# A change to a kernel

A Trainium2 kernel in raw Bass. Each change is traced through the code before it is run; then its result is given, and at the end why.

## The inputs

From the reference program:

~~~python
kernel_name = 'mk_adj_ffn_d1_adj_r2_12a894'
_drawn_inputs = setup_inputs
def setup_inputs(seed: int=0):
    np.random.seed(seed)
    _w = jnp.asarray
    def _rec_inputs():
        import jax
        import jax.numpy as jnp
        _gk = jax.random.key(seed)
        x = -0.0005207 + 1.001 * jax.random.normal(jax.random.fold_in(_gk, 1), (4096, 128), jnp.float32)
        _a = jax.random.bernoulli(jax.random.fold_in(_gk, 2), 0.00195312, (4096, 4096))
        _af = _a.astype(jnp.float32)
        adj = _af
        return (x, adj)
    x, adj = _rec_inputs()
    def _L0_gnn_setup():
        import jax, jax.numpy as jnp
        import numpy as np
        N, M, D = (4096, 4096, 128)
        GAMMA = 0.1
        NEG = -9000000000000000.0
        XAVIER_GAIN = 1.414
        key = jax.random.key(seed)
        k1, k2, k3, k4, k5 = jax.random.split(key, 5)
        input1 = jax.random.normal(k1, (N, D), dtype=jnp.float32)
        input2 = jax.random.normal(k2, (M, D), dtype=jnp.float32)
        adj = (jax.random.uniform(k3, (N, M)) < 0.004).astype(jnp.float32)
        std = XAVIER_GAIN * float(np.sqrt(2.0 / (D + 1)))
        a1 = jax.random.normal(k4, (D, 1), dtype=jnp.float32) * std
        a2 = jax.random.normal(k5, (D, 1), dtype=jnp.float32) * std
        return {'input1': input1, 'input2': input2, 'adj': adj, 'a1': a1, 'a2': a2}
    _L0_gnn_all = _L0_gnn_setup()
    _L0_gnn_in = {k: v for k, v in _L0_gnn_all.items() if k in ('input2', 'a1', 'a2')}
    del _L0_gnn_all
    def _L0_ffn_setup():
        import jax, jax.numpy as jnp
        import numpy as np
        IN_CH = 128
        OUT_CH = 128
        key = jax.random.key(seed)
        kx, kw, kb = jax.random.split(key, 3)
        x = jax.random.normal(kx, (8, 2048, IN_CH), dtype=jnp.float32)
        bound = 1.0 / np.sqrt(IN_CH)
        weight = jax.random.uniform(kw, (OUT_CH, IN_CH), dtype=jnp.float32, minval=-bound, maxval=bound)
        bias = jax.random.uniform(kb, (OUT_CH,), dtype=jnp.float32, minval=-bound, maxval=bound)
        return {'x': x, 'weight': weight, 'bias': bias}
    _L0_ffn_all = _L0_ffn_setup()
    _L0_ffn_in = {k: v for k, v in _L0_ffn_all.items() if k in ('weight', 'bias')}
    del _L0_ffn_all
    return {'x': x, 'adj': adj, 'L0_gnn_input2': _L0_gnn_in['input2'], 'L0_gnn_a1': _L0_gnn_in['a1'], 'L0_gnn_a2': _L0_gnn_in['a2'], 'L0_ffn_weight': _L0_ffn_in['weight'], 'L0_ffn_bias': _L0_ffn_in['bias']}
def setup_inputs(seed=0):
    import zlib
    import numpy as np
    out = dict(_drawn_inputs(seed))
    spreads = {}
    factors = {'L0_ffn_bias': 3.466}
    for name, (base, spread) in spreads.items():
        noise = np.random.default_rng([zlib.crc32(name.encode()), seed]).standard_normal(out[name].shape)
        drawn = base * np.exp(spread * noise) if base else spread * noise
        out[name] = jnp.asarray(drawn.astype(out[name].dtype))
    for name, factor in factors.items():
        out[name] = (out[name] * factor).astype(out[name].dtype)
    return out
~~~

## The kernel

This version passes the check below. Parts that the changes do not touch are left out, as marked.

~~~python
from contextlib import ExitStack
from math import log
import concourse.bass as bass
from concourse import mybir
ALU = mybir.AluOpType
ACT = mybir.ActivationFunctionType
AX = mybir.AxisListType
F32 = mybir.dt.float32
F16 = mybir.dt.float16
I32 = mybir.dt.int32
BF16 = mybir.dt.bfloat16
P = 128
N, M, D = 4096, 4096, 128
TILES = 2
CHUNK = TILES * P
CHUNKS = N // CHUNK
JT = M // P
QUARTERS = 4
QJ = JT // QUARTERS
RJ = 6
RJ0 = 4
WC = D + 1
EPS = 1e-5
SLOPE = 0.2
GAMMA = 0.1
WSCALE = 4096.0
LOSCALE = 2048.0
STEEP = -1e30
TINY = 1e-30
EPI = 7
PRE = 7
S2_RANGE = 17.0
RANGE_AT = CHUNKS - 2
IN2_LIMIT = 65000.0
IN2_FLOOR = 16.0
NEG = 9e15
GEN = 31
def gnn_ffn(nc, x, adj, in2, a1, a2, w_t, bias, s1_rows, out):
    with ExitStack() as ctx:
        def sb(name, shape, dt):
            return ctx.enter_context(nc.sbuf_tensor(name, shape, dt))
        def ps(name, shape, dt):
            return ctx.enter_context(nc.psum_tensor(name, shape, dt))
        def sem(name):
            return ctx.enter_context(nc.semaphore(name))
        stage = sb("stage", [P, QUARTERS, QJ * CHUNK], F32)
        adj_b = [sb(f"adj_b{b}", [P, JT, CHUNK], BF16) for b in range(2)]
# ... lines 48 to 51 left out
        w_y, w_u, w_v = [w[:, :].rearrange("p (t a b) -> p t a b", a=2, b=WC) for w in weights]
# ... lines 53 to 61 left out
        o_buf = [late[:, 3 + b, :] for b in range(2)]
# ... lines 63 to 69 left out
        ident = sb("ident", [P, P], F32)
# ... lines 71 to 82 left out
        x_pre = [sb(f"x_pre{b}", [P, TILES, D], F32) for b in range(2)]
# ... lines 84 to 89 left out
        pre_s1 = [sb(f"pre_s1_{b}", [P, TILES], F32) for b in range(2)]
# ... lines 91 to 93 left out
        s1_bc = [sb(f"s1_bc{b}", [P, CHUNK], F32) for b in range(2)]
# ... lines 95 to 108 left out
        acc_y = [ps(f"acc_y{t}", [P, 512], F32) for t in range(TILES)]
        acc_u = [ps(f"acc_u{t}", [P, 512], F32) for t in range(TILES)]
        acc_v = [ps(f"acc_v{t}", [P, 512], F32) for t in range(TILES)]
        turned = ps("turned", [P, 512], F32)
        small = ps("small", [P, 512], F32)
        xnt_ps = turned[:, 0:CHUNK]
        ffn_ps = small[:, 0:CHUNK]
        outside_ps = small[0:1, CHUNK:CHUNK + 1]
        def as_f32(buf):
            return buf[:, :, :].rearrange("p a b -> p (a b)").bitcast(F32).rearrange(
                "p (q r) -> p q r", q=2)
        halves = [as_f32(plus[0]), as_f32(plus[1])]
        gen_e = [halves[q // 2][:, q % 2, :] for q in range(QUARTERS)]
        halves_m = [as_f32(minus[0]), as_f32(minus[1])]
# ... lines 123 to 132 left out
        ffn_w_landed = sem("ffn_w_landed")
        adj_landed = [sem(f"adj_landed{q}") for q in range(QUARTERS)]
        xpre_landed = [sem(f"xpre_landed{b}") for b in range(2)]
        xres_landed = [sem(f"xres_landed{b}") for b in range(2)]
        out_stored = [sem(f"out_stored{b}") for b in range(2)]
        s1_stored = [sem(f"s1_stored{b}") for b in range(2)]
        s1_landed = [sem(f"s1_landed{b}") for b in range(2)]
        consts_ready = sem("consts_ready")
        ident_zeroed = sem("ident_zeroed")
        waits_apart = sem("waits_apart")
        range_step = sem("range_step")
        range_ops = sem("range_ops")
        outside_summed = sem("outside_summed")
# ... lines 146 to 173 left out
        pre_pool = sem("pre_pool")
        pre_scaled = sem("pre_scaled")
        ac_ready = sem("ac_ready")
        cast_done = sem("cast_done")
        steep_done = sem("steep_done")
        plus_ready = sem("plus_ready")
# ... lines 180 to 184 left out
        y_done = sem("y_done")
        lin_step = sem("lin_step")
        y_left = sem("y_left")
# ... lines 188 to 196 left out
        out_ready = sem("out_ready")
        def cols(tile):
            return slice(tile * P, (tile + 1) * P)
        def run_slots(eng, slot):
            for c in range(4):
                slot(c, c % 2)
            with eng.Fori(2, CHUNKS // 2 - 1) as pair:
                slot(2 * pair, 0)
                slot(2 * pair + 1, 1)
            slot(CHUNKS - 2, 0)
            slot(CHUNKS - 1, 1)
        def landed(n, b):
            return 16 * (n // 2 + 1) if isinstance(n, int) else 8 * (n - b) + 16
        def inner(c):
            return not isinstance(c, int) or c >= 1
        def ahead(c, k):
            return not isinstance(c, int) or c + k < CHUNKS
        def wait_apart(eng, signal, value):
            eng.wait_ge(signal, value)
            eng.sem_inc(waits_apart)
        def range_left(eng):
            eng.wait_ge(outside_ready, 1)
            return eng.value_load(outside[0:1, 0:1], min_val=0, max_val=P)
        block = ctx.enter_context(nc.Block())
        @block.sync
        def _(sp):
            def load_adj(n, q):
                sp.dma_start(stage[:, q, :], adj[n, q]).then_inc(adj_landed[q], 16)
            def store_s1(n, b):
                sp.wait_ge(pre_pool, PRE * n + 3)
                sp.dma_start(s1_rows[n].rearrange("(t p) -> p t", p=P), pre_s1[b][:, :],
                             allow_slow_non_contiguous=True).then_inc(s1_stored[b], 16)
            def spread_s1(n, b):
                sp.wait_ge(s1_stored[b], landed(n, b))
                if not isinstance(n, int) or n >= 2:
                    sp.wait_ge(steep_done, 4 * n - 4)
                    sp.wait_ge(plus_ready, 4 * n - 4)
                sp.dma_start(s1_bc[b][:, :], s1_rows[n].partition_broadcast(P)).then_inc(s1_landed[b], 16)
            sp.dma_start(a2_bc[:, :], a2.partition_broadcast(P)).then_inc(a2_landed, 16)
            sp.dma_start(in2_f[:, 0:QJ, :], in2[:, 0]).then_inc(in2_landed[0], 16)
            sp.dma_start(a1_bc[:, :], a1.partition_broadcast(P)).then_inc(a1_landed, 16)
            for b in range(2):
                sp.dma_start(x_pre[b][:, :, :], x[b]).then_inc(xpre_landed[b], 16)
            for q in range(1, QUARTERS):
                sp.dma_start(in2_f[:, q * QJ:(q + 1) * QJ, :], in2[:, q]).then_inc(in2_landed[q], 16)
            load_adj(0, 0)
            load_adj(0, 1)
            store_s1(0, 0)
            load_adj(0, 2)
            spread_s1(0, 0)
            load_adj(0, 3)
            sp.dma_start(x_res[0][:, :, :], x[0]).then_inc(xres_landed[0], 16)
            sp.dma_start(wt_sb[:, :], w_t).then_inc(ffn_w_landed, 16)
            sp.dma_start(bias_bc[:, :], bias.partition_broadcast(P)).then_inc(ffn_w_landed, 16)
            for q in range(QUARTERS):
                sp.wait_ge(cast_done, q + 1)
                load_adj(1, q)
                if q == 1:
                    store_s1(1, 1)
                if q == 2:
                    spread_s1(1, 1)
            def slot(c, b):
                if ahead(c, 2):
                    sp.wait_ge(pre_scaled, c + 1)
                    sp.dma_start(x_pre[b][:, :, :], x[c + 2]).then_inc(xpre_landed[b], 16)
                if ahead(c, 1):
                    if inner(c):
                        sp.wait_ge(y_left, 2 * c)
                    sp.dma_start(x_res[1 - b][:, :, :], x[c + 1]).then_inc(xres_landed[1 - b], 16)
                if ahead(c, 2):
                    for q in range(QUARTERS):
                        sp.wait_ge(cast_done, 4 * c + 5 + q)
                        load_adj(c + 2, q)
                        if q == 1:
                            store_s1(c + 2, b)
                        if q == 2:
                            spread_s1(c + 2, b)
                if inner(c):
                    sp.wait_ge(out_ready, c)
                    sp.dma_start(out[c - 1], o_buf[1 - b]).then_inc(out_stored[1 - b], 16)
            run_slots(sp, slot)
            last = (CHUNKS - 1) % 2
            sp.wait_ge(out_ready, CHUNKS)
            sp.dma_start(out[CHUNKS - 1], o_buf[last]).then_inc(out_stored[last], 16)
            count = range_left(sp)
            for b in range(2):
                sp.wait_ge(out_stored[b], 16 * CHUNKS // 2)
            with sp.If(count != 0):
                sp.dma_start(gen_in2[:, :, 0:D], in2.rearrange("p q j d -> p (q j) d")).then_inc(gen_weights, 16)
                with sp.Fori(0, CHUNKS) as n:
                    for q in range(QUARTERS):
                        sp.dma_start(stage[:, q, :], adj[n, q]).then_inc(gen_loaded, 16)
                    sp.dma_start(s1_bc[0][:, :], s1_rows[n].partition_broadcast(P)).then_inc(gen_loaded, 16)
                    sp.dma_start(x_res[0][:, :, :], x[n]).then_inc(gen_loaded, 16)
                    sp.wait_ge(gen_step, GEN * n + GEN)
                    sp.dma_start(out[n], o_buf[0]).then_inc(gen_stored, 16)
                    wait_apart(sp, gen_stored, 16 * n + 16)
        @block.gpsimd
        def _(pool):
            nc.gpsimd.memset(ident[:, :], 0.0).then_inc(ident_zeroed, 1)
            nc.gpsimd.memset(ones[:, :], 1.0)
            nc.gpsimd.memset(neg_half[:, :], -0.5)
# ... lines 299 to 301 left out
            def row_sums(n, b):
                wait_apart(pool, pre_moments, TILES * (n + 1))
                nc.gpsimd.tensor_scalar(pre_var[:, :], pre_mv[:, :, 1], EPS, None,
                                        ALU.add).then_inc(pre_pool, 1)
                pool.wait_ge(pre_pool, PRE * n + 1)
                nc.gpsimd.tensor_tensor(pre_rstd[b][:, :], pre_var[:, :], neg_half[:, :],
                                        ALU.pow).then_inc(pre_pool, 1)
                pool.wait_ge(pre_pool, PRE * n + 2)
                pool.wait_ge(pre_scaled, n + 1)
                if not isinstance(n, int) or n >= 2:
                    pool.wait_ge(ac_ready, n - 1)
                    pool.wait_ge(s1_stored[b], landed(n, b) - 16)
                nc.gpsimd.tensor_tensor(pre_s1[b][:, :], pre_dot[b][:, :], pre_rstd[b][:, :],
                                        ALU.mult).then_inc(pre_pool, 1)
            def factors(n, b, first):
                wait_apart(pool, pre_pool, PRE * n + 3)
                if first:
                    pool.wait_ge(g_ready, 1)
                nc.gpsimd.tensor_scalar(pre_h[:, :], pre_s1[b][:, :], g_col[:, 0:1], None,
                                        ALU.add).then_inc(pre_pool, 1)
                wait_apart(pool, pre_pool, PRE * n + 4)
                nc.gpsimd.tensor_scalar(ac_arg[b][:, 0, :], pre_h[:, :], 1.0 - SLOPE, 0.0,
                                        ALU.mult, ALU.min).then_inc(pre_pool, 1)
                nc.gpsimd.tensor_scalar(ac_arg[b][:, 2, :], pre_h[:, :], SLOPE - 1.0, 0.0,
                                        ALU.mult, ALU.min).then_inc(pre_pool, 1)
                wait_apart(pool, pre_pool, PRE * n + 6)
                nc.gpsimd.tensor_scalar(ac_arg[b][:, 1, :], ac_arg[b][:, 0, :], -log(LOSCALE), None,
                                        ALU.add).then_inc(pre_pool, 1)
            def post(n, b):
                wait_apart(pool, post_moments, TILES * (n + 1))
# ... lines 332 to 338 left out
                else:
                    pool.wait_ge(out_ready, n)
                for t in range(TILES):
                    last_add = nc.gpsimd.tensor_tensor(x1_bias[:, t, :], x1[b][:, t, :], bias_bc[:, :], ALU.add)
                last_add.then_inc(x1b_ready, 1)
            def low_y(q):
                qs = slice(q * QJ, (q + 1) * QJ)
                pool.wait_ge(in2_landed[q], 16)
                if q:
                    pool.wait_ge(wy_ready_pool, q)
                nc.gpsimd.tensor_scalar(val[2][:, :, 0:D], in2_f[:, qs, :], WSCALE, 1.0,
                                        ALU.mult, ALU.mult).then_inc(y_val, 1)
                pool.wait_ge(wy_high, q + 1)
                pool.wait_ge(y_val, q + 1)
                nc.gpsimd.tensor_tensor(w_y[:, qs, 1, 0:D], val[2][:, :, 0:D], w_y[:, qs, 0, 0:D],
                                        ALU.subtract).then_inc(wy_ready_pool, 1)
# ... lines 355 to 364 left out
            def low_v(q):
                qs = slice(q * QJ, (q + 1) * QJ)
                v = val_v[q % 2]
                pool.wait_ge(v_high, q + 1)
                nc.gpsimd.tensor_tensor(w_v[:, qs, 1, :], v, w_v[:, qs, 0, :], ALU.subtract).then_inc(v_low, 1)
# ... lines 370 to 386 left out
            low_v(QUARTERS - 1)
            def slot(c, b):
                if inner(c):
                    post(c - 1, 1 - b)
                if ahead(c, 2):
                    row_sums(c + 2, b)
                    factors(c + 2, b, False)
# ... lines 394 to 404 left out
        def _(act):
            def cast(n, q, b):
                act.wait_ge(adj_landed[q], 16 * (n + 1))
                if not isinstance(n, int) or n >= 2:
                    act.wait_ge(y_done, 2 * n - 2)
                    act.wait_ge(minus_ready, 4 * n - 4)
                nc.scalar.activation(adj_b[b][:, q * QJ:(q + 1) * QJ, :], stage[:, q, :], ACT.Copy)\
                    .then_inc(cast_done, 1)
            def sign_tests(n, q, b, tests=RJ):
                h = q % 2
                if q >= 2 or not isinstance(n, int) or n >= 1:
                    act.wait_ge(plus_ready, 4 * n + q - 1)
                for k in range(tests):
                    jt = (q + 1) * QJ - tests + k
                    ins = nc.scalar.activation(steep[:, h, k, :], s1_bc[b][:, :], ACT.Relu,
                                               bias=steep_s2[:, jt:jt + 1], scale=STEEP)
                ins.then_inc(steep_done, 1)
            def exps(n, b):
                act.wait_ge(pre_pool, PRE * (n + 1))
                if not isinstance(n, int) or n >= 2:
                    act.wait_ge(tile_left, 2 * n - 2)
                nc.scalar.activation(ac[b][:, :, :], ac_arg[b][:, :, :], ACT.Exp).then_inc(ac_ready, 1)
            def numerator(n, t, b):
                act.wait_ge(u_done, 2 * n + t + 1)
                act.wait_ge(ac_ready, n + 1)
                nc.scalar.activation(num[t][:, :], acc_u[t][:, 0:WC], ACT.Copy,
                                     scale=ac[b][:, 0, t:t + 1]).then_inc(num_ready, 1)
            def copy_turned(n):
                act.wait_ge(xn_turned, n + 1)
                if inner(n):
                    act.wait_ge(ffn_done, n)
                nc.scalar.activation(xn_t, xnt_ps, ACT.Copy).then_inc(xnt_ready, 1)
            for q in range(QUARTERS):
                act.wait_ge(in2_landed[q], 16)
                nc.scalar.activation(w_y[:, q * QJ:(q + 1) * QJ, 0, 0:D], in2_f[:, q * QJ:(q + 1) * QJ, :],
                                     ACT.Copy, scale=WSCALE).then_inc(wy_high, 1)
            cast(0, 0, 0)
            act.wait_ge(bd_arg_ready, 2)
            nc.scalar.activation(bd[:, :, :], bd_arg[:, :, :], ACT.Exp).then_inc(bd_ready, 1)
            cast(0, 1, 0)
            act.wait_ge(s2_signs, 2)
            def high_u(q):
                act.wait_ge(u_val, 2 * q + 2)
                nc.scalar.activation(w_u[:, q * QJ:(q + 1) * QJ, 0, :], val[q % 2], ACT.Copy,
                                     scale=1.0 / LOSCALE).then_inc(u_high, 1)
            def high_v(q):
                act.wait_ge(v_val, 2 * q + 2)
                nc.scalar.activation(w_v[:, q * QJ:(q + 1) * QJ, 0, :], val_v[q % 2], ACT.Copy).then_inc(v_high, 1)
            high_u(0)
            high_u(1)
            cast(0, 2, 0)
            high_v(0)
            high_u(2)
            act.wait_ge(s1_landed[0], 16)
            sign_tests(0, 0, 0, RJ0)
            cast(0, 3, 0)
            high_v(1)
            high_u(3)
            sign_tests(0, 1, 0, RJ0)
            cast(1, 0, 1)
            high_v(2)
            sign_tests(0, 2, 0, RJ0)
            cast(1, 1, 1)
            high_v(3)
            sign_tests(0, 3, 0, RJ0)
            exps(0, 0)
            cast(1, 2, 1)
            cast(1, 3, 1)
            def slot(c, b):
                def prepare(q):
                    if ahead(c, 1):
                        if q == 0:
                            act.wait_ge(s1_landed[1 - b], landed(c + 1, 1 - b))
                        if isinstance(c, int) and c == 1:
                            if q == 0:
                                cast(2, 0, 0)
                                cast(2, 1, 0)
                        elif inner(c):
                            cast(c + 1, q, 1 - b)
                        sign_tests(c + 1, q, 1 - b)
                order = ["first", "second", 0, 1, 2, 3] if isinstance(c, int) and c == 0 else \
                    [0, "cast", 1, "first", "second", 2, 3] if isinstance(c, int) and c == 1 else \
                    [0, 1, "first", 2, 3, "second"]
                for step in order:
                    if step == "cast":
                        cast(2, 2, 0)
                        cast(2, 3, 0)
                    elif step == "first":
                        numerator(c, 0, b)
                    elif step == "second":
                        numerator(c, 1, b)
                    else:
                        prepare(step)
                    if step == 2 and inner(c):
                        copy_turned(c - 1)
                    if step == 3 and ahead(c, 1):
                        exps(c + 1, 1 - b)
            run_slots(act, slot)
            copy_turned(CHUNKS - 1)
            with act.If(range_left(act) != 0):
                with act.Fori(0, CHUNKS) as n:
                    act.wait_ge(gen_step, GEN * n + 14)
                    for q in range(QUARTERS):
                        ins = nc.scalar.activation(gen_e[q], gen_e[q], ACT.Exp)
                    ins.then_inc(gen_step, 1)
        @block.tensor
        def _(pe):
            def turn(n):
                pe.wait_ge(xn_ready, n + 1)
                if inner(n):
                    pe.wait_ge(xnt_ready, n)
                for t in range(TILES):
                    ins = nc.tensor.transpose(xnt_ps[:, cols(t)], xn[:, t, :], ident[:, :])
                ins.then_inc(xn_turned, 1)
            def linear(n):
                pe.wait_ge(xnt_ready, n + 1)
                if inner(n):
                    pe.wait_ge(out_ready, n)
                if isinstance(n, int) and n == RANGE_AT:
                    pe.wait_ge(range_step, 5)
                    nc.tensor.matmul(outside_ps, range_col[:, 6:7], ones[:, 0:1],
                                     start=True, stop=True).then_inc(outside_summed, 1)
                for t in range(TILES):
                    ins = nc.tensor.matmul(ffn_ps[:, cols(t)], xn_t[:, cols(t)], wt_sb[:, :],
                                           start=True, stop=True)
                ins.then_inc(ffn_done, 1)
            def quarter(acc, left, right, t, q):
                for jt in range(q * QJ, (q + 1) * QJ):
                    ins = nc.tensor.matmul(acc[:, 0:2 * WC], left[:, jt, cols(t)],
                                           right[:, jt, :, :].rearrange("p a b -> p (a b)"),
                                           start=(jt == 0), stop=(jt == JT - 1))
                return ins
            def product(acc, left, right, t, ready, c):
                for q in range(QUARTERS):
                    if t == 0:
                        pe.wait_ge(ready, 4 * c + q + 1)
                    ins = quarter(acc, left, right, t, q)
                return ins
            pe.wait_ge(consts_ready, 1)
            pe.wait_ge(smax_ready, 1)
            nc.tensor.transpose(g_ps[0:1, :], s2_max[:, :], ident[:, :]).then_inc(smax_turned, 1)
            pe.wait_ge(top_ready, 1)
            nc.tensor.matmul(g_bc_ps, ones[0:1, :], top[0:1, :], start=True, stop=True).then_inc(top_spread, 1)
            def y_product(n, b):
                for t in range(TILES):
                    pe.wait_ge(y_left, 2 * n + t - 1)
                    product(acc_y[t], adj_b[b], w_y, t, cast_done, n).then_inc(y_done, 1)
            for q in range(QUARTERS):
                pe.wait_ge(cast_done, q + 1)
                if q < 2:
                    pe.wait_ge(wy_ready_pool, q + 1)
                else:
                    pe.wait_ge(wy_ready_dve, q - 1)
                for t in range(TILES):
                    ins = quarter(acc_y[t], adj_b[0], w_y, t, q)
                    if q == QUARTERS - 1:
                        ins.then_inc(y_done, 1)
            pe.wait_ge(g_ready, 1)
            for q in range(QUARTERS):
                pe.wait_ge(plus_ready, q + 1)
                pe.wait_ge(u_low, q + 1)
                for t in range(TILES):
                    ins = quarter(acc_u[t], plus[0], w_u, t, q)
                    if q == QUARTERS - 1:
# ... lines 569 to 575 left out
            def slot(c, b):
                if isinstance(c, int) and c == 1:
                    pe.wait_ge(tile_left, 2)
                    for q in range(QUARTERS):
                        pe.wait_ge(plus_ready, 4 + q + 1)
                        for t in range(TILES):
                            ins = quarter(acc_u[t], plus[1], w_u, t, q)
                            if q == QUARTERS - 1:
                                ins.then_inc(u_done, 1)
                        pe.wait_ge(minus_ready, 4 + q + 1)
                        for t in range(TILES):
                            ins = quarter(acc_v[t], minus[1], w_v, t, q)
                            if q == QUARTERS - 1:
                                ins.then_inc(tile_done, 1)
                    pe.wait_ge(ffn_w_landed, 32)
                    turn(0)
                elif inner(c):
                    for t in range(TILES):
                        pe.wait_ge(tile_left, 2 * c + t - 1)
                        product(acc_u[t], plus[b], w_u, t, plus_ready, c).then_inc(u_done, 1)
                        if t == 1 and isinstance(c, int) and c == 2:
                            turn(c - 1)
                        product(acc_v[t], minus[b], w_v, t, minus_ready, c).then_inc(tile_done, 1)
                        if t == 0 and not (isinstance(c, int) and c == 2):
                            turn(c - 1)
                    linear(c - 1)
                if ahead(c, 1):
                    y_product(c + 1, 1 - b)
                if isinstance(c, int) and c == 1:
                    linear(0)
            run_slots(pe, slot)
            turn(CHUNKS - 1)
            linear(CHUNKS - 1)
            with pe.If(range_left(pe) != 0):
                pe.wait_ge(gen_ones, 1)
                with pe.Fori(0, CHUNKS) as n:
# ... lines 612 to 616 left out
                    nc.tensor.matmul(small[:, 0:CHUNK], ones[:, :], late[:, 0, :],
                                     start=True, stop=True).then_inc(gen_step, 1)
                    pe.wait_ge(gen_step, GEN * n + 15)
                    for acc, left in ((acc_u, gen_e), (acc_y, [stage[:, q, :] for q in range(QUARTERS)])):
# ... lines 621 to 636 left out
        def _(dve):
            def pre_start(n, b):
                dve.wait_ge(xpre_landed[b], landed(n, b))
                if inner(n):
                    dve.wait_ge(pre_pool, PRE * n)
                for t in range(TILES):
                    nc.vector.bn_stats(pre_st[:, t, :], x_pre[b][:, t, :]).then_inc(pre_stats, 1)
                wait_apart(dve, pre_stats, TILES * (n + 1))
                for t in range(TILES):
                    nc.vector.bn_aggr(pre_mv[:, t, :], pre_st[:, t, :]).then_inc(pre_moments, 1)
                if not inner(n):
                    dve.wait_ge(a1_landed, 16)
                for t in range(TILES):
                    dve.wait_ge(pre_moments, TILES * n + t + 1)
                    ins = nc.vector.scalar_tensor_tensor(
                        out=junk[:, t, :], in0=x_pre[b][:, t, :], scalar=pre_mv[:, t, 0:1], in1=a1_bc[:, :],
                        op0=ALU.subtract, op1=ALU.mult, accum_out=pre_dot[b][:, t:t + 1])
                ins.then_inc(pre_scaled, 1)
            def compare(n, q, b, tests=RJ):
                dve.wait_ge(cast_done, 4 * n + q + 1)
                for jt in range(q * QJ, (q + 1) * QJ - tests):
                    nc.vector.scalar_tensor_tensor(out=plus[b][:, jt, :], in0=s1_bc[b][:, :],
                                                   scalar=neg_s2[:, jt:jt + 1], in1=adj_b[b][:, jt, :],
                                                   op0=ALU.is_gt, op1=ALU.mult)
            def combine(n, q, b, tests=RJ):
                lo, mid, hi = q * QJ, (q + 1) * QJ - tests, (q + 1) * QJ
                dve.wait_ge(steep_done, 4 * n + q + 1)
                nc.vector.tensor_tensor(plus[b][:, mid:hi, :], adj_b[b][:, mid:hi, :], steep[:, q % 2, 0:tests, :],
                                        ALU.is_gt).then_inc(plus_ready, 1)
                dve.wait_ge(plus_ready, 4 * n + q + 1)
                nc.vector.tensor_tensor(minus[b][:, lo:hi, :], adj_b[b][:, lo:hi, :], plus[b][:, lo:hi, :],
                                        ALU.subtract).then_inc(minus_ready, 1)
            def masks(n, q, b):
                compare(n, q, b)
                combine(n, q, b)
            def linear_part(n, t, b):
                g = 2 * n + t
                y_scale = (1.0 - GAMMA) / WSCALE
                if t == 0:
                    dve.wait_ge(xres_landed[b], landed(n, b))
                dve.wait_ge(y_done, g + 1)
                if inner(n):
                    dve.wait_ge(tile_left, g - 1)
                nc.vector.scalar_tensor_tensor(out=lin[t][:, :], in0=acc_y[t][:, 0:D], scalar=y_scale,
                                               in1=x_res[b][:, t, :], op0=ALU.mult,
                                               op1=ALU.add).then_inc(lin_step, 1)
                nc.vector.tensor_scalar(deg[t][:, :], acc_y[t][:, D:WC], GAMMA, None,
                                        ALU.mult).then_inc(lin_step, 1)
                dve.wait_ge(lin_step, 2 * g + 2)
                nc.vector.scalar_tensor_tensor(out=lin2[t][:, :], in0=acc_y[t][:, WC:WC + D], scalar=y_scale,
                                               in1=lin[t][:, :], op0=ALU.mult,
                                               op1=ALU.add).then_inc(y_left, 1)
            def epilogue(n, t, b):
                g = 2 * n + t
                def after(step):
                    dve.wait_ge(epi_step, EPI * g + step)
                dve.wait_ge(num_ready, g + 1)
                nc.vector.scalar_tensor_tensor(out=num2[t][:, :], in0=acc_u[t][:, WC:2 * WC],
# ... lines 695 to 718 left out
            def post_start(n):
                if inner(n):
                    wait_apart(dve, post_pool, 2 * n)
                wait_apart(dve, tile_left, 2 * n + 2)
                for t in range(TILES):
                    nc.vector.bn_aggr(post_mv[:, t, :], post_st[:, t, :]).then_inc(post_moments, 1)
            def post_end(n, b):
                dve.wait_ge(post_pool, 2 * n + 2)
                dve.wait_ge(post_moments, 2 * n + 2)
                if inner(n):
                    dve.wait_ge(xn_turned, n)
                for t in range(TILES):
                    ins = nc.vector.tensor_scalar(xn[:, t, :], x1[b][:, t, :], post_mv[:, t, 0:1],
                                                  post_rstd[:, t:t + 1], ALU.subtract, ALU.mult)
                ins.then_inc(xn_ready, 1)
            def finish(n, b):
                dve.wait_ge(ffn_done, n + 1)
                dve.wait_ge(x1b_ready, n + 1)
                if not isinstance(n, int) or n >= 2:
                    dve.wait_ge(out_stored[b], 16 * (n // 2) if isinstance(n, int) else 8 * (n - b))
                if isinstance(n, int) and n == RANGE_AT:
                    dve.wait_ge(outside_summed, 1)
                    nc.vector.tensor_copy(outside[:, :], outside_ps).then_inc(outside_ready, 1)
                nc.vector.tensor_tensor(o_buf[b], ffn_ps, late[:, 2, :],
                                        ALU.add).then_inc(out_ready, 1)
            def range_check(q):
                nc.vector.tensor_reduce(in2_top[:, q:q + 1], w_y[:, q * QJ:(q + 1) * QJ, 0, 0:D], AX.XY, ALU.max,
                                        apply_absolute_value=True).then_inc(range_step, 1)
                if q < QUARTERS - 1:
                    return
                nc.vector.tensor_scalar(range_col[:, 0:1], g_col[:, 0:1], S2_RANGE, None, ALU.subtract)
                nc.vector.tensor_reduce(range_col[:, 1:2], s2[:, :], AX.X, ALU.min).then_inc(range_ops, 1)
                dve.wait_ge(range_step, QUARTERS)
                nc.vector.tensor_reduce(range_col[:, 2:3], in2_top[:, :], AX.X, ALU.max).then_inc(range_ops, 1)
                dve.wait_ge(range_ops, 2)
                nc.vector.tensor_tensor(range_col[:, 3:4], range_col[:, 1:2], range_col[:, 0:1], ALU.is_ge)
                nc.vector.tensor_scalar(range_col[:, 4:5], range_col[:, 2:3], IN2_LIMIT, None, ALU.is_le)
                nc.vector.tensor_scalar(range_col[:, 5:6], range_col[:, 2:3], IN2_FLOOR, None,
                                        ALU.is_ge).then_inc(range_ops, 1)
                dve.wait_ge(range_ops, 3)
                nc.vector.tensor_tensor(range_col[:, 7:8], range_col[:, 3:4], range_col[:, 4:5],
                                        ALU.mult).then_inc(range_ops, 1)
                dve.wait_ge(range_ops, 4)
                nc.vector.tensor_tensor(range_col[:, 0:1], range_col[:, 7:8], range_col[:, 5:6],
                                        ALU.mult).then_inc(range_ops, 1)
                dve.wait_ge(range_ops, 5)
                nc.vector.tensor_scalar(range_col[:, 6:7], range_col[:, 0:1], 0.0, None,
                                        ALU.is_equal).then_inc(range_step, 1)
# ... lines 767 to 791 left out
            def low_y(q):
                qs = slice(q * QJ, (q + 1) * QJ)
                dve.wait_ge(wy_high, q + 1)
                nc.vector.scalar_tensor_tensor(out=w_y[:, qs, 1, 0:D], in0=in2_f[:, qs, :], scalar=WSCALE,
                                               in1=w_y[:, qs, 0, 0:D], op0=ALU.mult,
                                               op1=ALU.subtract).then_inc(wy_ready_dve, 1)
            def value_u(q):
                qs = slice(q * QJ, (q + 1) * QJ)
                if q >= 2:
                    dve.wait_ge(u_high, q - 1)
                    dve.wait_ge(u_low, q - 1)
                v = val[q % 2]
                nc.vector.scalar_tensor_tensor(
                    out=v[:, :, 0:D], in0=in2_f[:, qs, :], scalar=WSCALE * LOSCALE,
                    in1=bd[:, 0, qs].unsqueeze(2).to_broadcast([P, QJ, D]),
                    op0=ALU.mult, op1=ALU.mult).then_inc(u_val, 1)
                nc.vector.tensor_scalar(v[:, :, D], bd[:, 0, qs], WSCALE * LOSCALE, None,
                                        ALU.mult).then_inc(u_val, 1)
            def low_u(q):
                qs = slice(q * QJ, (q + 1) * QJ)
                dve.wait_ge(u_high, q + 1)
                dve.wait_ge(u_val, 2 * q + 2)
                nc.vector.scalar_tensor_tensor(out=w_u[:, qs, 1, :], in0=w_u[:, qs, 0, :], scalar=-LOSCALE,
                                               in1=val[q % 2], op0=ALU.mult, op1=ALU.add).then_inc(u_low, 1)
            low_y(2)
            dve.wait_ge(bd_ready, 1)
            value_u(0)
            value_u(1)
            pre_start(1, 1)
            dve.wait_ge(s1_landed[0], 16)
            dve.wait_ge(s2_signs, 2)
            low_u(0)
            value_u(2)
            low_y(3)
            low_u(1)
            compare(0, 0, 0, RJ0)
            combine(0, 0, 0, RJ0)
            value_u(3)
            low_u(2)
            compare(0, 1, 0, RJ0)
            combine(0, 1, 0, RJ0)
            low_u(3)
# ... lines 834 to 836 left out
            for t in range(TILES):
                linear_part(0, t, 0)
            def slot(c, b):
                if inner(c):
                    for t in range(TILES):
                        linear_part(c, t, b)
                    post_end(c - 1, 1 - b)
                if ahead(c, 2):
                    pre_start(c + 2, b)
                if isinstance(c, int) and c == CHUNKS - 1:
                    for q in range(QUARTERS):
                        range_check(q)
                if ahead(c, 1):
                    dve.wait_ge(s1_landed[1 - b], landed(c + 1, 1 - b))
                    if not inner(c):
                        dve.wait_ge(v_low, QUARTERS)
                order = ["compare", "first", "second", "combine", 1, 2, 3] if isinstance(c, int) and c == 0 else \
                    [0, 1, "first", 2, 3, "second"]
                for step in order:
                    if step == "first":
                        epilogue(c, 0, b)
                    elif step == "second":
                        epilogue(c, 1, b)
                    elif step == "compare":
                        compare(1, 0, 1)
                    elif step == "combine":
                        combine(1, 0, 1)
                    elif ahead(c, 1):
                        masks(c + 1, step, 1 - b)
                    if step == 3 and inner(c) and ahead(c, 1):
                        finish(c - 1, 1 - b)
                post_start(c)
                if not ahead(c, 1):
                    finish(c - 1, 1 - b)
            run_slots(dve, slot)
            last = CHUNKS - 1
            post_end(last, last % 2)
            finish(last, last % 2)
            with dve.If(range_left(dve) != 0):
                dve.wait_ge(gen_weights, 16)
                nc.vector.memset(gen_in2[:, :, D:WC], 1.0).then_inc(gen_ones, 1)
                with dve.Fori(0, CHUNKS) as n:
                    quarters = range(QUARTERS)
                    def after(step):
                        dve.wait_ge(gen_step, GEN * n + step)
                    dve.wait_ge(gen_loaded, 16 * 6 * n + 16 * 6)
                    for jt in range(JT):
# ... lines 884 to 911 left out
                    nc.vector.tensor_tensor(gen_max[:, 0:2 * CHUNK], gen_max[:, 0:2 * CHUNK],
                                            gen_max[:, 2 * CHUNK:4 * CHUNK], ALU.max).then_inc(gen_step, 1)
                    after(7)
                    nc.vector.tensor_tensor(gen_max[:, 0:CHUNK], gen_max[:, 0:CHUNK],
                                            gen_max[:, CHUNK:2 * CHUNK], ALU.max).then_inc(gen_step, 1)
                    after(9)
                    nc.vector.tensor_reduce(gen_mcol[:, :], turned[:, 0:CHUNK].rearrange("p (t j) -> p t j", j=P),
# ... lines 919 to 923 left out
                    after(12)
                    nc.vector.tensor_copy(s1_bc[1][:, :], small[:, 0:CHUNK]).then_inc(gen_step, 1)
                    after(13)
                    for q in quarters:
# ... lines 928 to 975 left out
def kernel(x, adj, L0_gnn_input2, L0_gnn_a1, L0_gnn_a2, L0_ffn_weight, L0_ffn_bias):
# ... lines 977 to 992 left out
    aps = [nc.dram_tensor(name, a.shape, F32, kind="ExternalInput").ap() for name, a in arrays.items()]
    s1_rows = nc.dram_tensor("s1_rows", (CHUNKS, CHUNK), F32, kind="Internal").ap()
    out = nc.dram_tensor("out", (CHUNKS, P, TILES * D), F32, kind="ExternalOutput").ap()
# ... lines 996 to 999 left out
~~~

## The check

Each version is built for the chip and then run in the instruction-level simulator with its race detector on. The run must end, and the outputs must be finite and agree with the reference within bounds. A version can fail by a data race, a semaphore race, a deadlock, NaN or inf, wrong values, a read of memory that it has not written, or a refusal by the build. The simulator fills memory that was never written with NaN and refuses most reads of bytes that still belong to an earlier tile.

## Change 1, to the kernel above

~~~diff
--- before.py
+++ after.py
@@ -113,6 +113,7 @@
         small = ps("small", [P, 512], F32)
         xnt_ps = turned[:, 0:CHUNK]
         ffn_ps = small[:, 0:CHUNK]
+        spread_ps = small[:, CHUNK:2 * CHUNK]
         outside_ps = small[0:1, CHUNK:CHUNK + 1]
         def as_f32(buf):
             return buf[:, :, :].rearrange("p a b -> p (a b)").bitcast(F32).rearrange(
@@ -136,7 +137,8 @@
         xres_landed = [sem(f"xres_landed{b}") for b in range(2)]
         out_stored = [sem(f"out_stored{b}") for b in range(2)]
         s1_stored = [sem(f"s1_stored{b}") for b in range(2)]
-        s1_landed = [sem(f"s1_landed{b}") for b in range(2)]
+        s1_spread = sem("s1_spread")
+        s1_ready = sem("s1_ready")
         consts_ready = sem("consts_ready")
         ident_zeroed = sem("ident_zeroed")
         waits_apart = sem("waits_apart")
@@ -223,15 +225,8 @@
             def load_adj(n, q):
                 sp.dma_start(stage[:, q, :], adj[n, q]).then_inc(adj_landed[q], 16)
             def store_s1(n, b):
-                sp.wait_ge(pre_pool, PRE * n + 3)
-                sp.dma_start(s1_rows[n].rearrange("(t p) -> p t", p=P), pre_s1[b][:, :],
-                             allow_slow_non_contiguous=True).then_inc(s1_stored[b], 16)
-            def spread_s1(n, b):
-                sp.wait_ge(s1_stored[b], landed(n, b))
-                if not isinstance(n, int) or n >= 2:
-                    sp.wait_ge(steep_done, 4 * n - 4)
-                    sp.wait_ge(plus_ready, 4 * n - 4)
-                sp.dma_start(s1_bc[b][:, :], s1_rows[n].partition_broadcast(P)).then_inc(s1_landed[b], 16)
+                sp.wait_ge(s1_ready, n + 1)
+                sp.dma_start(s1_rows[n:n + 1, :], s1_bc[b][0:1, :]).then_inc(s1_stored[b], 16)
             sp.dma_start(a2_bc[:, :], a2.partition_broadcast(P)).then_inc(a2_landed, 16)
             sp.dma_start(in2_f[:, 0:QJ, :], in2[:, 0]).then_inc(in2_landed[0], 16)
             sp.dma_start(a1_bc[:, :], a1.partition_broadcast(P)).then_inc(a1_landed, 16)
@@ -241,9 +236,7 @@
                 sp.dma_start(in2_f[:, q * QJ:(q + 1) * QJ, :], in2[:, q]).then_inc(in2_landed[q], 16)
             load_adj(0, 0)
             load_adj(0, 1)
-            store_s1(0, 0)
             load_adj(0, 2)
-            spread_s1(0, 0)
             load_adj(0, 3)
             sp.dma_start(x_res[0][:, :, :], x[0]).then_inc(xres_landed[0], 16)
             sp.dma_start(wt_sb[:, :], w_t).then_inc(ffn_w_landed, 16)
@@ -251,30 +244,30 @@
             for q in range(QUARTERS):
                 sp.wait_ge(cast_done, q + 1)
                 load_adj(1, q)
-                if q == 1:
-                    store_s1(1, 1)
-                if q == 2:
-                    spread_s1(1, 1)
-            def slot(c, b):
-                if ahead(c, 2):
-                    sp.wait_ge(pre_scaled, c + 1)
-                    sp.dma_start(x_pre[b][:, :, :], x[c + 2]).then_inc(xpre_landed[b], 16)
-                if ahead(c, 1):
-                    if inner(c):
+            sp.wait_ge(pre_scaled, 1)
+            sp.dma_start(x_pre[0][:, :, :], x[2]).then_inc(xpre_landed[0], 16)
+            store_s1(0, 0)
+            store_s1(1, 1)
+            for c in range(CHUNKS):
+                b = c % 2
+                if c + 3 < CHUNKS:
+                    sp.wait_ge(pre_scaled, c + 2)
+                    sp.dma_start(x_pre[1 - b][:, :, :], x[c + 3]).then_inc(xpre_landed[1 - b], 16)
+                if c + 1 < CHUNKS:
+                    if c:
                         sp.wait_ge(y_left, 2 * c)
                     sp.dma_start(x_res[1 - b][:, :, :], x[c + 1]).then_inc(xres_landed[1 - b], 16)
-                if ahead(c, 2):
+                if c + 2 < CHUNKS:
                     for q in range(QUARTERS):
                         sp.wait_ge(cast_done, 4 * c + 5 + q)
                         load_adj(c + 2, q)
-                        if q == 1:
-                            store_s1(c + 2, b)
-                        if q == 2:
-                            spread_s1(c + 2, b)
-                if inner(c):
-                    sp.wait_ge(out_ready, c)
-                    sp.dma_start(out[c - 1], o_buf[1 - b]).then_inc(out_stored[1 - b], 16)
-            run_slots(sp, slot)
+                if c >= 2:
+                    sp.wait_ge(out_ready, c - 1)
+                    sp.dma_start(out[c - 2], o_buf[b]).then_inc(out_stored[b], 16)
+                if c + 2 < CHUNKS:
+                    store_s1(c + 2, b)
+            sp.wait_ge(out_ready, CHUNKS - 1)
+            sp.dma_start(out[CHUNKS - 2], o_buf[CHUNKS % 2]).then_inc(out_stored[CHUNKS % 2], 16)
             last = (CHUNKS - 1) % 2
             sp.wait_ge(out_ready, CHUNKS)
             sp.dma_start(out[CHUNKS - 1], o_buf[last]).then_inc(out_stored[last], 16)
@@ -282,6 +275,8 @@
             for b in range(2):
                 sp.wait_ge(out_stored[b], 16 * CHUNKS // 2)
             with sp.If(count != 0):
+                for b in range(2):
+                    sp.wait_ge(s1_stored[b], 16 * CHUNKS // 2)
                 sp.dma_start(gen_in2[:, :, 0:D], in2.rearrange("p q j d -> p (q j) d")).then_inc(gen_weights, 16)
                 with sp.Fori(0, CHUNKS) as n:
                     for q in range(QUARTERS):
@@ -310,7 +305,7 @@
                 pool.wait_ge(pre_scaled, n + 1)
                 if not isinstance(n, int) or n >= 2:
                     pool.wait_ge(ac_ready, n - 1)
-                    pool.wait_ge(s1_stored[b], landed(n, b) - 16)
+                    pool.wait_ge(s1_spread, n - 1)
                 nc.gpsimd.tensor_tensor(pre_s1[b][:, :], pre_dot[b][:, :], pre_rstd[b][:, :],
                                         ALU.mult).then_inc(pre_pool, 1)
             def factors(n, b, first):
@@ -429,6 +424,13 @@
                 act.wait_ge(ac_ready, n + 1)
                 nc.scalar.activation(num[t][:, :], acc_u[t][:, 0:WC], ACT.Copy,
                                      scale=ac[b][:, 0, t:t + 1]).then_inc(num_ready, 1)
+            def copy_spread(n, b):
+                act.wait_ge(s1_spread, n + 1)
+                if not isinstance(n, int) or n >= 2:
+                    act.wait_ge(steep_done, 4 * n - 4)
+                    act.wait_ge(plus_ready, 4 * n - 4)
+                    act.wait_ge(s1_stored[b], landed(n, b) - 16)
+                nc.scalar.activation(s1_bc[b][:, :], spread_ps, ACT.Copy).then_inc(s1_ready, 1)
             def copy_turned(n):
                 act.wait_ge(xn_turned, n + 1)
                 if inner(n):
@@ -442,6 +444,7 @@
             act.wait_ge(bd_arg_ready, 2)
             nc.scalar.activation(bd[:, :, :], bd_arg[:, :, :], ACT.Exp).then_inc(bd_ready, 1)
             cast(0, 1, 0)
+            copy_spread(0, 0)
             act.wait_ge(s2_signs, 2)
             def high_u(q):
                 act.wait_ge(u_val, 2 * q + 2)
@@ -455,7 +458,7 @@
             cast(0, 2, 0)
             high_v(0)
             high_u(2)
-            act.wait_ge(s1_landed[0], 16)
+            act.wait_ge(s1_ready, 1)
             sign_tests(0, 0, 0, RJ0)
             cast(0, 3, 0)
             high_v(1)
@@ -468,13 +471,14 @@
             high_v(3)
             sign_tests(0, 3, 0, RJ0)
             exps(0, 0)
+            copy_spread(1, 1)
             cast(1, 2, 1)
             cast(1, 3, 1)
             def slot(c, b):
                 def prepare(q):
                     if ahead(c, 1):
                         if q == 0:
-                            act.wait_ge(s1_landed[1 - b], landed(c + 1, 1 - b))
+                            act.wait_ge(s1_ready, c + 2)
                         if isinstance(c, int) and c == 1:
                             if q == 0:
                                 cast(2, 0, 0)
@@ -495,10 +499,12 @@
                         numerator(c, 1, b)
                     else:
                         prepare(step)
-                    if step == 2 and inner(c):
-                        copy_turned(c - 1)
                     if step == 3 and ahead(c, 1):
                         exps(c + 1, 1 - b)
+                if ahead(c, 2):
+                    copy_spread(c + 2, b)
+                if inner(c):
+                    copy_turned(c - 1)
             run_slots(act, slot)
             copy_turned(CHUNKS - 1)
             with act.If(range_left(act) != 0):
@@ -516,8 +522,19 @@
                 for t in range(TILES):
                     ins = nc.tensor.transpose(xnt_ps[:, cols(t)], xn[:, t, :], ident[:, :])
                 ins.then_inc(xn_turned, 1)
+            def spread(n, b):
+                pe.wait_ge(pre_pool, PRE * n + 3)
+                if not isinstance(n, int) or n >= 1:
+                    pe.wait_ge(s1_ready, n)
+                if not isinstance(n, int) or n >= 4:
+                    pe.wait_ge(out_ready, n - 3)
+                for t in range(TILES):
+                    ins = nc.tensor.matmul(spread_ps[:, cols(t)], pre_s1[b][:, t:t + 1].to_broadcast([P, P]),
+                                           ident[:, :], start=True, stop=True)
+                ins.then_inc(s1_spread, 1)
             def linear(n):
                 pe.wait_ge(xnt_ready, n + 1)
+                pe.wait_ge(s1_ready, n + 4 if not isinstance(n, int) else min(n + 4, CHUNKS))
                 if inner(n):
                     pe.wait_ge(out_ready, n)
                 if isinstance(n, int) and n == RANGE_AT:
@@ -545,10 +562,10 @@
             nc.tensor.transpose(g_ps[0:1, :], s2_max[:, :], ident[:, :]).then_inc(smax_turned, 1)
             pe.wait_ge(top_ready, 1)
             nc.tensor.matmul(g_bc_ps, ones[0:1, :], top[0:1, :], start=True, stop=True).then_inc(top_spread, 1)
-            def y_product(n, b):
-                for t in range(TILES):
-                    pe.wait_ge(y_left, 2 * n + t - 1)
-                    product(acc_y[t], adj_b[b], w_y, t, cast_done, n).then_inc(y_done, 1)
+            def y_product(n, t, b):
+                pe.wait_ge(y_left, 2 * n + t - 1)
+                product(acc_y[t], adj_b[b], w_y, t, cast_done, n).then_inc(y_done, 1)
+            spread(0, 0)
             for q in range(QUARTERS):
                 pe.wait_ge(cast_done, q + 1)
                 if q < 2:
@@ -559,6 +576,7 @@
                     ins = quarter(acc_y[t], adj_b[0], w_y, t, q)
                     if q == QUARTERS - 1:
                         ins.then_inc(y_done, 1)
+            spread(1, 1)
             pe.wait_ge(g_ready, 1)
             for q in range(QUARTERS):
                 pe.wait_ge(plus_ready, q + 1)
@@ -587,22 +605,26 @@
                             ins = quarter(acc_v[t], minus[1], w_v, t, q)
                             if q == QUARTERS - 1:
                                 ins.then_inc(tile_done, 1)
+                    spread(3, 1)
                     pe.wait_ge(ffn_w_landed, 32)
                     turn(0)
                 elif inner(c):
                     for t in range(TILES):
                         pe.wait_ge(tile_left, 2 * c + t - 1)
                         product(acc_u[t], plus[b], w_u, t, plus_ready, c).then_inc(u_done, 1)
-                        if t == 1 and isinstance(c, int) and c == 2:
+                        if t == 1:
+                            if ahead(c, 2):
+                                spread(c + 2, b)
                             turn(c - 1)
                         product(acc_v[t], minus[b], w_v, t, minus_ready, c).then_inc(tile_done, 1)
-                        if t == 0 and not (isinstance(c, int) and c == 2):
-                            turn(c - 1)
+                if ahead(c, 1):
+                    y_product(c + 1, 0, 1 - b)
+                if inner(c):
                     linear(c - 1)
                 if ahead(c, 1):
-                    y_product(c + 1, 1 - b)
-                if isinstance(c, int) and c == 1:
-                    linear(0)
+                    y_product(c + 1, 1, 1 - b)
+                if not inner(c):
+                    spread(2, 0)
             run_slots(pe, slot)
             turn(CHUNKS - 1)
             linear(CHUNKS - 1)
@@ -818,12 +840,12 @@
             value_u(0)
             value_u(1)
             pre_start(1, 1)
-            dve.wait_ge(s1_landed[0], 16)
             dve.wait_ge(s2_signs, 2)
             low_u(0)
             value_u(2)
             low_y(3)
             low_u(1)
+            dve.wait_ge(s1_ready, 1)
             compare(0, 0, 0, RJ0)
             combine(0, 0, 0, RJ0)
             value_u(3)
@@ -840,6 +862,8 @@
                 if inner(c):
                     for t in range(TILES):
                         linear_part(c, t, b)
+                    if not isinstance(c, int) or c >= 2:
+                        finish(c - 2, b)
                     post_end(c - 1, 1 - b)
                 if ahead(c, 2):
                     pre_start(c + 2, b)
@@ -847,7 +871,7 @@
                     for q in range(QUARTERS):
                         range_check(q)
                 if ahead(c, 1):
-                    dve.wait_ge(s1_landed[1 - b], landed(c + 1, 1 - b))
+                    dve.wait_ge(s1_ready, c + 2)
                     if not inner(c):
                         dve.wait_ge(v_low, QUARTERS)
                 order = ["compare", "first", "second", "combine", 1, 2, 3] if isinstance(c, int) and c == 0 else \
@@ -863,8 +887,6 @@
                         combine(1, 0, 1)
                     elif ahead(c, 1):
                         masks(c + 1, step, 1 - b)
-                    if step == 3 and inner(c) and ahead(c, 1):
-                        finish(c - 1, 1 - b)
                 post_start(c)
                 if not ahead(c, 1):
                     finish(c - 1, 1 - b)
~~~

### Trace

1. Hunks in order.
 - `spread_ps = small[:, CHUNK:2 * CHUNK]` is a new view of bank `small`, shared with `ffn_ps` and `outside_ps`.
 - `s1_landed` becomes `s1_spread` and `s1_ready`.
 - SP: `spread_s1` goes, `store_s1` now stores row 0 of `s1_bc[b]`, the slots are unrolled in Python, `x_pre` is loaded one slot earlier and `out` stored one slot later.
 - SP general branch: waits on `s1_stored`.
 - Pool: `row_sums` waits on `s1_spread`.
 - ACT: `copy_spread` is added and `copy_turned` moves to the slot's end.
 - PE: `spread` is added, `linear` gets a wait, `y_product` is split per tile, `turn` moves.
 - DVE: waits on `s1_ready`, and `finish(c - 2)` moves to the slot's start.

2. Is the new matmul the old value and legal? Stationary is `pre_s1[b][:, t:t + 1].to_broadcast([P, P])`, moving is `ident`. out[m, j] = sum over k of s1[k, t]·ident[k, j] = s1[j, t], on every row m. Column t*128+j gets s1[j, t], which is what "(t p) -> p t" stored before. The operands are SBUF fp32 and the output is 128 columns in PSUM, within a bank. ACT reads PSUM and writes SBUF, which is allowed. A zero step within a partition is an ordinary element step. Start=True on each tile clears bits and not data, per the Trainium skill's PSUM page, so the second tile leaves the first tile's values alone, and nothing in this bank accumulates across instructions.

3. Bank `small` is touched by PE (spread, linear), ACT (copy_spread) and DVE (finish). The skill says any two of these engines on one bank and quadrant collide, even at disjoint columns, so all must be ordered.
 - PE slot c issues spread(c+2), then linear(c-1). Before spread(c+2), the last linear was linear(c-2). `pe.wait_ge(out_ready, n - 3)` with n=c+2 is c-1, which finish(c-2) delivers. At c=2: spread(4) needs out_ready 1, finish(0). At c=13: spread(15) needs 12, finish(11).
 - spread(2) and spread(3) come before linear(0) in PE order, so their missing wait is harmless.
 - linear(c-1) waits s1_ready c+3, so copy_spread(c+2) has read. At c=1: linear(0) needs 4, copy_spread(3). At c=14: min(17, 16)=16.
 - spread(n) waits s1_ready n, so the preceding copy is over.
 - finish(c-1) follows linear(c-1) through ffn_done. ACT's next read follows spread(c+3), behind out_ready c.
 All three pairs are ordered.

4. Does `outside_ps`, column 256, overlap spread tile 0? Its matmul is in linear(14), behind s1_ready 16. Every spread and copy is finished by then. No overlap in time.

5. `g_ps` and `g_bc_ps` are defined on lines left out. Could they be in `small`, with DVE still reading when spread(0) writes? The printed `pe.wait_ge(g_ready, 1)` stands before the first `acc_u` matmul rather than before `acc_y`, which points toward the acc_u or acc_v banks. It is not settled by printed lines.

6. s1_bc[b] overwritten by copy_spread(n): readers are sign_tests, compare and the store DMA. The waits are steep_done 4n-4, plus_ready 4n-4 and s1_stored[b] at landed-16. For n=2: 4, 4, 16, all from chunk 0. For n=3: 8, 8, s1_stored[1] 16. For loop n, 8(n-b) gives 48 at n=6. Compares precede the combine that increments plus_ready on the strictly ordered DVE. Consumers wait s1_ready: ACT and DVE slot c use c+2, matching copy_spread(c+1). The first use waits 1.

7. pre_s1[b] rewritten by row_sums(n): `s1_spread` n-1 means spread(n-2) finished, and ac_ready n-1 covers the exponent buffer. At n=2 the value is 1, spread(0). It is ordered.

8. Does the prologue hang? ACT halts at copy_spread(0) after cast(0,1); it needs spread(0), pre_pool 3 and the g steps on PE. DVE's pre_start(0) and Pool's row_sums(0) are in left-out lines. The printed DVE tail begins at low_y(2), before value_u, so nothing printed makes them wait for high_u. spread(1) needs pre_pool 10 and s1_ready 1; pre_start(1) follows value_u(1), which needs only bd_ready. copy_spread(1) follows exps(0,0); ACT before it waits on masks and v values, none of which needs the u products. SP needs cast_done 4 at most before loading chunk 1, then stores. A cycle is not visible.

9. Slot 1: spread(3) needs pre_pool 24 (Pool post(0), then row_sums(3)) and s1_ready 3 (ACT end of slot 0, from spread(2) at PE's end of slot 0). linear(0) needs copy_turned(0) and copy_spread(3) at the ACT slot end. ACT before that needs u_done 4, plus_ready up to 10 and cast inputs, all available without linear(0). y_product(2, 1) then runs. No cycle.

10. Middle slot c: DVE linear_part(c) needs y_done 2c+2, from PE slot c-1 after linear(c-2), which needs ACT's slot c-1 end. That ACT end needs masks(c, 1) and u_done from slot c-1, both earlier. DVE finish(c-2) needs x1b_ready c-1: Pool post(c-2) in slot c-1, which waits out_ready c-2 from finish(c-3) at DVE slot c-1's start. Pool post(c-1) waits out_ready c-1, given by finish(c-2) before post_end(c-1) and pre_start(c+2); row_sums(c+2) then frees spread(c+2). turn(c-1) needs xn_ready c and xnt_ready c-1. Nothing points back.

11. Did moving finish free a buffer too early? x1[b] is overwritten by epilogue(c+1); Pool's read for chunk c-1 ends with x1b_ready c. finish(c-1) now sits at slot c+1's start, before that epilogue, and waits for it. For x1[0]: finish(0) in slot 2 precedes epilogue(2). The order is kept. `epilogue` is only partly printed.

12. finish runs for 0..13 in slots 2..15, then 14, then 15: each once. In the loop, c starts at 4, n=2, out_stored wait 8(n-b)=16, correct. SP stores out[0..13] in slots 2..15, then 14 from o_buf[0], then 15 from o_buf[1]. The waits out_ready c-1, 15 and 16 match.

13. x_pre: x[2] waits pre_scaled 1; x[c+3] waits c+2, chunk c+1's last reader, same buffer 1-b. xpre_landed is not advanced early, since that counter's wait preceded pre_scaled. s1_stored: store n+2 follows copy_spread(n+2), which waited for store n, so two are never in flight. The branch's 16*CHUNKS//2 = 128 is eight stores.

14. copy_turned(n) waits ffn_done n, so xn_t is free; turn waits xnt_ready n. In slot 15 copy_turned(14) and the trailing copy_turned(15) both remain.

15. The riskiest new access is PE's spread write into `small` beside DVE's finish; `pe.wait_ge(out_ready, n - 3)` and the s1_ready wait in `linear` close it. The residual doubt is the unprinted place of `g_bc_ps` and the prologue order on Pool. A pass is forecast.

Verdict before the run: it passes the check (chance of passing: 82 in 100).

### Result

The version failed with a semaphore race.

~~~text
SemaphoreRace: The program ends on core 0 but no engine of the core is ordered after these semaphore increments. Wait for each on core 0 before the program ends (a plain Pool drain also waits for Pool's own DMAs):
  semaphore $117 s1_stored0: SP (I-283) (incremented it to 128)
  semaphore $118 s1_stored1: SP (I-297) (incremented it to 128)
~~~

## Trying a fix

The message says that the increments of `s1_stored0` and `s1_stored1` to 128 by SP's DMAs are ordered before nothing at the program's end. Each semaphore counts eight stores of 16. The last stores are those of chunks 14 and 15, and `copy_spread` waits only for `landed(n, b) - 16`, which is 112 there. The sole waits for 128 stand inside `with sp.If(count != 0):`, which the run does not need to enter. The removed `spread_s1` used to wait for `landed(n, b)` after every store, so its removal set this off. A repair can wait for both last stores on every path. The place beside SP's `out_stored` waits does that and still precedes the branch's reads of `s1_rows`. The other printed DMA semaphores of the change keep consumers for their last increments.

~~~diff
--- before.py
+++ after.py
@@ -275,7 +275,6 @@
             for b in range(2):
                 sp.wait_ge(out_stored[b], 16 * CHUNKS // 2)
+                sp.wait_ge(s1_stored[b], 16 * CHUNKS // 2)
             with sp.If(count != 0):
-                for b in range(2):
-                    sp.wait_ge(s1_stored[b], 16 * CHUNKS // 2)
                 sp.dma_start(gen_in2[:, :, 0:D], in2.rearrange("p q j d -> p (q j) d")).then_inc(gen_weights, 16)
                 with sp.Fori(0, CHUNKS) as n:
~~~

SP now waits for 128 on both semaphores whichever way the branch goes, so the two last increments are ordered before the end. Eight stores per buffer make 128 exact, and all are issued before the wait, so it cannot hang. The branch keeps its ordering, because the waits precede it. The message names only these two semaphores. The remaining risk is a wrong value or another fault that this report hid, which looks small since the run reached its end. Chance of passing: 94 in 100.

The patched version passed the check.

The run confirms that the two unconditional waits for 128 close the last stores; the patched version was not run on a chip. It cures the fault. The branch keeps the order it had. What it gives up is that the path that skips the branch now waits for two small stores before SP ends. The same waits placed after the last `store_s1`, before `range_left(sp)`, would also serve.

## Why change 1 failed

The check's rule, as its message puts it, decides the case: some engine of the core has to be ordered after every DMA's semaphore increment before the program ends. Before the change `spread_s1` supplied that order for every chunk, through `sp.wait_ge(s1_stored[b], landed(n, b))`.

On a chip, `s1_rows` is read only inside the branch, behind the waits, so this run's output does not depend on the unfinished stores.

The trace in hindsight. Step 13 stopped short: "The branch's 16*CHUNKS//2 = 128 is eight stores." The count is right, but the step did not ask whether the wait runs, although step 1 had filed it under "SP general branch". The question to put was who waits for the last store when `count` is 0. Step 1 also wrote that "`spread_s1` goes", and no step listed its wait `sp.wait_ge(s1_stored[b], landed(n, b))` as gone with it.

The riskiest access named in step 15, PE's write into `small`, was not what the message reports. Step 3's order for it held in the patched version's run.

To carry over. When a change removes a wait for a DMA's semaphore, check that on every path to the program's end some engine of the core is still ordered after that semaphore's last increment; a wait inside a runtime `If` does not count for the path that skips it.
